# Housekeeping in the gated cross-attention and expert block: a size constant renamed, two semaphores dropped from the declarations, explicit waits on the gate scales added on two engines

A Trainium2 kernel in raw Bass, reviewed for correctness before it was run.

## The reference

~~~python
import numpy as np
import jax
import jax.numpy as jnp
def _softmax(x, axis=-1):
    return jax.nn.softmax(x, axis=axis)
def _gelu(x):
    return jax.nn.gelu(x, approximate=True)
def _silu(x):
    return jax.nn.silu(x)
def _sigmoid(x):
    return jax.nn.sigmoid(x)
def _layernorm(x, axis=-1, eps=1e-05):
    m = jnp.mean(x, axis=axis, keepdims=True)
    v = jnp.var(x, axis=axis, keepdims=True)
    return (x - m) / jnp.sqrt(v + eps)
def _scatter_add(tgt, idx, src, axis=0):
    return tgt.at[idx].add(src)
def _segment_sum(src, seg, n):
    return jax.ops.segment_sum(src, seg, n)
kernel_name = 'mk_flamingo_gated_d1_seqx_r4_d4fdd2'
def setup_inputs(seed: int=0):
    np.random.seed(seed)
    _w = jnp.asarray
    def _rec_inputs():
        import jax
        import jax.numpy as jnp
        _rk = jax.random.key(seed)
        x = 2.818e-05 + 1 * jax.random.normal(jax.random.fold_in(_rk, 1), (1, 2048, 256), jnp.float32)
        _lenS = 2048 - jax.random.randint(jax.random.fold_in(_rk, 7), (1,), 0, max(1, 2048 // 4) + 1, jnp.int32)
        _lenS2 = 1601 - jax.random.randint(jax.random.fold_in(_rk, 8), (1,), 0, max(1, 1601 // 4) + 1, jnp.int32)
        _ctx_1024P = jax.random.normal(jax.random.fold_in(_rk, 11), (1, 16, 256), jnp.float32)
        _ctx_1024c = jax.random.dirichlet(jax.random.fold_in(_rk, 511), 0.3 * jnp.ones((16,), jnp.float32), (1, 1601))
        _ctx_1024t = jnp.einsum('bsk,bkd->bsd', _ctx_1024c, _ctx_1024P)
        _ctx_1024t = _ctx_1024t * jax.lax.rsqrt(jnp.mean(jnp.square(_ctx_1024t)) + 1e-12) * 0.953939
        ctx_1024 = -0.000392918 + 0.999932 * (_ctx_1024t + 0.3 * jax.random.normal(jax.random.fold_in(_rk, 611), (1, 1601, 256), jnp.float32))
        _g = jax.random.normal(jax.random.fold_in(_rk, 9001), (2, 1), jnp.float32)
        _g = jnp.sign(_g) * jnp.maximum(jnp.abs(_g), 1.0) + (_g == 0) * 1.0
        g_xattn = _g[0]
        g_ffn = _g[1]
        return (x, ctx_1024, g_xattn, g_ffn)
    x, ctx_1024, g_xattn, g_ffn = _rec_inputs()
    def _L0_xattn_setup():
        import jax, jax.numpy as jnp
        import numpy as np
        key = jax.random.key(seed)
        k1, k2 = jax.random.split(key)
        B, S_ENC, S_DEC, D = (8, 512, 512, 256)
        enc_outputs = jax.random.normal(k1, (B, S_ENC, D), dtype=jnp.float32)
        dec_outputs = jax.random.normal(k2, (B, S_DEC, D), dtype=jnp.float32)
        return {'enc_outputs': enc_outputs, 'dec_outputs': dec_outputs}
    _L0_xattn_all = _L0_xattn_setup()
    _L0_xattn_in = {k: v for k, v in _L0_xattn_all.items() if k in ()}
    del _L0_xattn_all
    def _L0_ffn_setup():
        import jax, jax.numpy as jnp
        import numpy as np
        B, S, D, E, H, O = (4, 512, 256, 8, 512, 256)
        key = jax.random.key(seed)
        ks = jax.random.split(key, 8)
        sd = 1.0 / np.sqrt(D)
        sh = 1.0 / np.sqrt(H)
        return {'x': jax.random.normal(ks[0], (B, S, D), dtype=jnp.float32), 'gate_w': jax.random.uniform(ks[1], (D, E), jnp.float32, -sd, sd), 'gate_b': jax.random.uniform(ks[2], (E,), jnp.float32, -sd, sd), 'expert_w': jax.random.uniform(ks[3], (E, D, H), jnp.float32, -sd, sd), 'expert_b': jax.random.uniform(ks[4], (E, H), jnp.float32, -sd, sd), 'out_w': jax.random.uniform(ks[5], (H, O), jnp.float32, -sh, sh), 'out_b': jax.random.uniform(ks[6], (O,), jnp.float32, -sh, sh)}
    _L0_ffn_all = _L0_ffn_setup()
    _L0_ffn_in = {k: v for k, v in _L0_ffn_all.items() if k in ('gate_w', 'gate_b', 'expert_w', 'expert_b', 'out_w', 'out_b')}
    del _L0_ffn_all
    return {'x': x, 'ctx_1024': ctx_1024, 'g_xattn': g_xattn, 'g_ffn': g_ffn, 'L0_ffn_gate_w': _L0_ffn_in['gate_w'], 'L0_ffn_gate_b': _L0_ffn_in['gate_b'], 'L0_ffn_expert_w': _L0_ffn_in['expert_w'], 'L0_ffn_expert_b': _L0_ffn_in['expert_b'], 'L0_ffn_out_w': _L0_ffn_in['out_w'], 'L0_ffn_out_b': _L0_ffn_in['out_b']}
def reference(x, ctx_1024, g_xattn, g_ffn, L0_ffn_gate_w, L0_ffn_gate_b, L0_ffn_expert_w, L0_ffn_expert_b, L0_ffn_out_w, L0_ffn_out_b):
    import jax
    import jax.numpy as jnp
    def _L0_xattn_ref(enc_outputs, dec_outputs):
        import jax, jax.numpy as jnp
        import numpy as np
        a_t = jnp.einsum('bed,btd->bet', enc_outputs, dec_outputs)
        a_t = jax.nn.softmax(a_t, axis=-1)
        c_t = jnp.einsum('bet,bed->btd', a_t, enc_outputs)
        return c_t
    def _L0_ffn_ref(x, gate_w, gate_b, expert_w, expert_b, out_w, out_b):
        import jax, jax.numpy as jnp
        import numpy as np
        B, S, D, E, H, O = (4, 512, 256, 8, 512, 256)
        Bq, Sq, Dq = x.shape
        xt = x.reshape(-1, Dq)
        logits = xt @ gate_w + gate_b
        idx = jnp.argmax(logits, axis=-1)
        all_out = jnp.einsum('td,edh->teh', xt, expert_w) + expert_b[None]
        onehot = jax.nn.one_hot(idx, expert_w.shape[0], dtype=x.dtype)
        sel = jnp.einsum('te,teh->th', onehot, all_out)
        out = sel @ out_w + out_b
        return out.reshape(Bq, Sq, -1)
    x = x + jnp.tanh(g_xattn[0]) * _L0_xattn_ref(ctx_1024, _layernorm(x, axis=-1))
    x = x + jnp.tanh(g_ffn[0]) * _L0_ffn_ref(_layernorm(x, axis=-1), L0_ffn_gate_w, L0_ffn_gate_b, L0_ffn_expert_w, L0_ffn_expert_b, L0_ffn_out_w, L0_ffn_out_b)
    return x
_drawn_inputs = setup_inputs
def setup_inputs(seed=0):
    import zlib
    import numpy as np
    out = dict(_drawn_inputs(seed))
    spreads = {}
    factors = {'L0_ffn_expert_b': 6.845, 'L0_ffn_out_b': 5.484}
    for name, (base, spread) in spreads.items():
        noise = np.random.default_rng([zlib.crc32(name.encode()), seed]).standard_normal(out[name].shape)
        drawn = base * np.exp(spread * noise) if base else spread * noise
        out[name] = jnp.asarray(drawn.astype(out[name].dtype))
    for name, factor in factors.items():
        out[name] = (out[name] * factor).astype(out[name].dtype)
    return out
~~~

## The kernel before

This version passed the check below.

Parts that the change does not touch are left out, as marked.

~~~python
from contextlib import ExitStack
import concourse.bass as bass
from concourse import mybir
ALU = mybir.AluOpType
ACT = mybir.ActivationFunctionType
F32 = mybir.dt.float32
F16 = mybir.dt.float16
I32 = mybir.dt.int32
AX_X = mybir.AxisListType.X
P = 128
BANK = 512
LN2 = 0.6931471805599453
PROB_SHIFT = 10 * LN2
CTX_SCALE = 2.0 ** 16
C_UNSCALE = 2.0 ** -16
W_SCALE = 2.0 ** 8
M_SCALE = 2.0 ** -8
OUT_UNSCALE = 2.0 ** -8
EPS = 1e-5
def bass_flamingo_gated_block(
    nc: bass.Bass,
    x: bass.AP,
    ctx_rows: bass.AP,
    ctx_cols: bass.AP,
    g_xattn: bass.AP,
    g_ffn: bass.AP,
    gate_w: bass.AP,
    gate_b: bass.AP,
    expert_wt: bass.AP,
    expert_bt: bass.AP,
    out_w: bass.AP,
    out_b: bass.AP,
    out: bass.AP,
):
    _, T, D = x.shape
    S = ctx_rows.shape[1]
    NE, H, _ = expert_wt.shape
    O = out_w.shape[1]
    NT = T // P
    NS = -(-S // P)
    NF = S // P
    REST = S - NF * P
    SPARE = P - REST
    LEFT = REST - SPARE
    KD = D // P
    KH = H // P
    NC = T // BANK
    WS = 2
    NU = NE * KD
    WU = 4
    XG = 4
    NX = NT // XG
    POOL_T = T - BANK
    NSL = NT + NE - 1
    ROW = D + 3
    R_RS, R_NMR, R_ID = D, D + 1, D + 2
    ID_BITS = 3
    GROUP = 8
    NG_SLOT = -(-NSL // GROUP)
    NOBODY = 1 << 20
    REGION = P + T
    EMPTY0 = NE * REGION
    assert 0 < LEFT and REST + LEFT <= P
    assert KD == 2 and NC == 4 and NS == NF + 1 and NF % 2 == 0 and D == O == 256 and NE == 1 << ID_BITS
    def below(i, n):
        return isinstance(i, int) and i < n
    with ExitStack() as stack:
        def sb(name, shape, dt):
            return stack.enter_context(nc.sbuf_tensor(name, shape, dt))
        def sem(name):
            return stack.enter_context(nc.semaphore(name))
        xr = sb("xr", [P, NT, ROW], F32)
        xt = xr[:, :, 0:D]
        xr_id = xr[:, :, :].bitcast(I32)[:, :, R_ID]
        ctx = sb("ctx", [P, NS, D], F32)
        prob = sb("prob", [P, 2, T], F32)
        ynorm = prob[:, :, :].rearrange("p b (t d) -> p (b t) d", d=D)
        wT = prob[:, :, :].rearrange("p b t -> p (b t)").bitcast(F16)[:, 0:WU * 2 * KH * P].rearrange(
            "p (u s c d) -> p u s c d", u=WU, s=2, c=KH)
        yT_hi = sb("yT_hi", [P, KD, T], F16)
        yT_lo = sb("yT_lo", [P, KD, T], F16)
        fold_hi, fold_lo = yT_hi, yT_lo
        cT_hi = sb("cT_hi", [P, NS, D], F16)
        cT_lo = sb("cT_lo", [P, NS, D], F16)
        ctxn_hi, ctxn_lo = cT_hi, cT_lo
        p_hi = sb("p_hi", [P, NS, T], F16)
        p_lo = sb("p_lo", [P, NS, T], F16)
        ow = p_lo[:, NF, :].bitcast(F32).rearrange("p (c o) -> p c o", c=KH)
        wT_late = [p[:, NF - KH:NF, :] for p in (p_hi, p_lo)]
        srt = p_lo[:, :, :].rearrange("p j t -> p (j t)")[:, 0:NSL * ROW * 2].bitcast(F32).rearrange("p (s w) -> p s w", w=ROW)
        srt_id = p_lo[:, :, :].rearrange("p j t -> p (j t)")[:, 0:NSL * ROW * 2].bitcast(I32).rearrange("p (s w) -> p s w", w=ROW)
        bias2 = p_hi[0:2, 0, 0:NE * O]
        assert NSL * ROW * 2 <= (NF - KH) * T and NU - WU <= NT and NU == NT
# ... lines 94 to 99 left out
        bias_f = late[0:NE, 8 * D:9 * D]
        bias_hl = late[0:NE, 9 * D:10 * D].bitcast(F16).rearrange("e (s o) -> e s o", s=2)
        rest = 10 * D
        full = late[:, rest:rest + NE * NT].rearrange("p (e n) -> p e n", e=NE)
        before = late[:, rest + NE * NT:rest + NE * (NT + NE)].rearrange("p (e f) -> p e f", e=NE)
        rest += NE * (NT + NE)
        ended, begun, where = [late[:, rest + n * NSL * NE:rest + (n + 1) * NSL * NE].rearrange("p (s e) -> p s e", e=NE)
                               for n in range(3)]
        empty = sb("empty", [P, ROW], F32)
        empty_id = empty[:, :].bitcast(I32)[:, R_ID:R_ID + 1]
        ow_hi = sb("ow_hi", [P, KH, O], F16)
        ow_lo = sb("ow_lo", [P, KH, O], F16)
        eb = sb("eb", [P, KH, NE], F32)
        eb_hi = sb("eb_hi", [P, KH, NE], F16)
        eb_lo = sb("eb_lo", [P, KH, NE], F16)
        ob = sb("ob", [NE, O], F32)
        gw = sb("gw", [P, KD, NE], F32)
        gw_hi = sb("gw_hi", [P, KD, NE], F16)
        gw_lo = sb("gw_lo", [P, KD, NE], F16)
        gb = sb("gb", [P, NE], F32)
        gates = sb("gates", [P, 2], F32)
        tgates = sb("tgates", [P, 2], F32)
        gscale = sb("gscale", [P, 3], F32)
        ctxn_rest = sb("ctxn_rest", [P, D], F16)
        ctxn = sb("ctxn", [P, D], F32)
        ident = sb("ident", [P, P], F32)
        ones16 = sb("ones16", [P, P], F16)
        lower16 = sb("lower16", [P, P], F16)
        desc = sb("desc", [P, NE], F32)
        count_i = sb("count_i", [P, NSL], I32)
        first_i = sb("first_i", [P, NE], I32)
        where_i = sb("where_i", [P, NSL, NE], I32)
        first = sb("first", [P, NE], F32)
        where0 = sb("where0", [P, NSL, NE], F32)
        id_unit = sb("id_unit", [P, NG_SLOT, GROUP], F32)
        slots = sb("slots", [P, NSL], F32)
        thr = sb("thr", [P, NT], F32)
        earlier = sb("earlier", [P, NE, NE], F32)
        eps = sb("eps", [P, 1], F32)
        spare = sb("spare", [P, 2], F32)
        held = sb("held", [P, 1], F32)
        stat6 = sb("stat6", [P, NT, 6], F32)
        stat2 = sb("stat2", [P, NT, 2], F32)
        sd = sb("sd", [P, NT], F32)
        rs = sb("rs", [P, NT], F32)
        newt = sb("newt", [P, NT], F32)
        nmr = sb("nmr", [P, NT], F32)
        cmax = sb("cmax", [P, NC], F32)
        smax = sb("smax", [P, NS], F32)
        nbias = sb("nbias", [P, NS], F32)
        zsum = sb("zsum", [P, NS], F32)
        rz = sb("rz", [P, NS], F32)
        bstat6 = sb("bstat6", [P, 2, 6], F32)
        bstat2 = sb("bstat2", [P, 2, 2], F32)
        bsd = sb("bsd", [P, 2], F32)
        lg = sb("lg", [P, NE], F32)
        lmax = sb("lmax", [P, 1], F32)
        wsel = sb("wsel", [P, NE], F32)
        wmax = sb("wmax", [P, 1], F32)
        onehot = sb("onehot", [P, NT, NE], F16)
        seen = sb("seen", [P, NT + 1, NE], F16)
        placing = sb("placing", [P, NE], F32)
        place = sb("place", [P, NT], I32)
        tiles = sb("tiles", [P, NE], F32)
        start = sb("start", [P, NE], F32)
        end = sb("end", [P, NE], F32)
        slot_f = sb("slot_f", [P, NSL], F32)
        slot_id = sb("slot_id", [P, NG_SLOT, GROUP], F32)
        slot_ids = sb("slot_ids", [P, NG_SLOT], I32)
        end_row = sb("end_row", [P, NE], F32)
        slot_row = sb("slot_row", [P, NSL], I32)
        ps = stack.enter_context(nc.psum_tensor("ps", [P, 8, BANK], F32))
        C_BANKS, FOLD_BANKS, T_BANKS, G_BANK, R_BANK, BIAS_BANK = (7, 5), (2, 3, 4, 7), (6, 0), 1, 0, 4
        logits_ps = ps[:, G_BANK, 0:NE]
        rank_ps = ps[:, R_BANK, 0:NE]
        count_ps = ps[:, G_BANK, NE:2 * NE]
        sorted_rows = nc.dram_tensor("sorted_rows", [NE * REGION + P, ROW], F32, kind="Internal").ap()
        def sems(text):
            return [sem(name) for name in text.split()]
        x_first = sem("x_first")
        x_loaded = [sem(f"x_loaded{g}") for g in range(NX)]
        ctxT_loaded = [sem(f"ctxT_loaded{g}") for g in range(3)]
        ew_loaded = [sem(f"ew_loaded{w}") for w in range(WS)]
        slot_loaded = [sem(f"slot_loaded{s}") for s in range(NSL)]
        ctx_loaded, small_loaded, ow_loaded, bias_loaded, bias_spread = sems(
            "ctx_loaded small_loaded ow_loaded bias_loaded bias_spread")
        emptied, sorted_out, padded, out_stored = sems("emptied sorted_out padded out_stored")
        ident_zeroed, eps_ready, ident_ready, consts_ready, empty_ready, iota_done = sems(
            "ident_zeroed eps_ready ident_ready consts_ready empty_ready iota_done")
        stat6_done, stat2_done, sd_ready, rs_done, nmr_done, y_act, y_dve, y_pool = sems(
            "stat6_done stat2_done sd_ready rs_done nmr_done y_act y_dve y_pool")
        tr_ready, tr_hi_done, tr_lo_done, cT_hi_done, cT_ready = sems(
            "tr_ready tr_hi_done tr_lo_done cT_hi_done cT_ready")
        tanh_done, gscale_ready, w_scaled, w_hi_done, w_ready = sems("tanh_done gscale_ready w_scaled w_hi_done w_ready")
        chunk_ready, cmax_done = sems("chunk_ready cmax_done")
        scores_ready, smax_done, nbias_ready, exp_done, p_hi_ready, p_lo_ready, p_lo_pool_ready = sems(
            "scores_ready smax_done nbias_ready exp_done p_hi_ready p_lo_ready p_lo_pool_ready")
        rz_ready, ctxn_done, ctxn_hi_done, ctxn_ready = sems("rz_ready ctxn_done ctxn_hi_done ctxn_ready")
        bias_acc, bias_step, rest_ready = sems("bias_acc bias_step rest_ready")
        wT_scaled, wT_hi_done, wT_lo_done, fold_ready, fold_hi_done, fold_lo_done = sems(
            "wT_scaled wT_hi_done wT_lo_done fold_ready fold_hi_done fold_lo_done")
        c_ready, x1_done, b6_done, b2_done, bsd_ready, brs_done, bnmr_ready = sems(
            "c_ready x1_done b6_done b2_done bsd_ready brs_done bnmr_ready")
        y2_ready, y2T_ready, y2T_hi_done, y2T_lo_done = sems("y2_ready y2T_ready y2T_hi_done y2T_lo_done")
        logits_ready, lg_done, lmax_done, wsel_done, wmax_done, onehot_ready, seen_ready = sems(
            "logits_ready lg_done lmax_done wsel_done wmax_done onehot_ready seen_ready")
        rank_ready, place_added, place_masked, place_ready = sems("rank_ready place_added place_masked place_ready")
        counts_ready, route_step, slot_ids_ready, slot_row_ready = sems(
            "counts_ready route_step slot_ids_ready slot_row_ready")
        z_act, z_dve, zT_ready, zT_hi_done, zT_lo_done, o_ready, o_done = sems(
            "z_act z_dve zT_ready zT_hi_done zT_lo_done o_ready o_done")
        x_view = x.rearrange("a (p i) d -> p (a i) d", i=NT)
        out_rows = out.rearrange("a t d -> (a t) d")
        ctx_full = ctx_rows[:, 0:NF * P, :].rearrange("a (j p) d -> p (a j) d", p=P)
        ctx_rest = ctx_rows[0, NF * P:S, :]
        ctxT_view = ctx_cols.rearrange("(k p) s -> p k s", p=P)
        CT_CUTS = (0, 2 * P, 8 * P, S)
        def group_io(n):
            src = ps[:, 6 + n % 2, :].rearrange("p (k c) -> p k c", k=KD)
            return src, [t[:, :, 2 * n * P:2 * (n + 1) * P] for t in (yT_hi, yT_lo)]
        NG = NT // 2
        def weights(n, part):
            return wT[:, n, part, :, :] if below(n, WU) else wT_late[part][:, :, bass.ds((n - WU) * P, P)]
        block = stack.enter_context(nc.Block())
        @block.sync
        def _(sp):
# ... lines 226 to 258 left out
            for e in range(NE + 1):
                sp.dma_start(sorted_rows[e * REGION:e * REGION + P, :], empty[:, :]).then_inc(padded, 16)
            sp.wait_ge(bias_step, 4)
            sp.wait_ge(c_ready, NT)
# ... lines 263 to 265 left out
            sp.wait_ge(slot_row_ready, 1)
            sp.wait_ge(sorted_out, 16 * NT)
            sp.wait_ge(padded, 16 * (NE + 1))
            for s in range(NSL):
                row = nc.sync.value_load(slot_row[0:1, s:s + 1], min_val=0, max_val=EMPTY0)
                sp.dma_start(srt[:, s, :], sorted_rows[bass.ds(row, P), :]).then_inc(slot_loaded[s], 16)
            sp.wait_ge(out_stored, 16 * NSL)
        @block.gpsimd
        def _(pool):
# ... lines 275 to 285 left out
            def norm_tiles(g):
                pool.wait_ge(nmr_done, g + 1)
                for i in range(XG * g + 2, XG * (g + 1)):
                    nc.gpsimd.tensor_scalar(ynorm[:, i, :], xt[:, i, :], rs[:, i:i + 1], nmr[:, i:i + 1],
                                            ALU.mult, ALU.add).then_inc(y_pool, 1)
            pool.wait_ge(ctxT_loaded[0], 16)
            split_columns(0, P)
# ... lines 293 to 314 left out
            def constants():
# ... lines 316 to 334 left out
                for e in range(NE):
                    nc.gpsimd.memset(desc[:, e:e + 1], float(NE - e)).then_inc(consts_ready, 1)
                for n in range(GROUP):
                    nc.gpsimd.memset(id_unit[:, :, n:n + 1], float(1 << ID_BITS * n)).then_inc(consts_ready, 1)
                nc.gpsimd.memset(slot_id[:, :, :], 0.0).then_inc(consts_ready, 1)
                nc.gpsimd.iota(xr_id, pattern=[[1, NT]], base=0, channel_multiplier=NT).then_inc(consts_ready, 1)
            def split_weight(n, whole, hi, lo):
# ... lines 342 to 379 left out
            def scatter(i):
                pool.wait_ge(place_ready, i + 1)
                pool.wait_ge(bnmr_ready, i + 1)
                nc.gpsimd.indirect_dma_start(sorted_rows, bass.IndirectOffsetOnAxis(ap=place[:, i:i + 1], axis=0),
                                             xr[:, i, :], None).then_inc(sorted_out, 16)
            for n in range(NU):
                weight_low(n)
# ... lines 387 to 390 left out
            for s in range(NSL):
                pool.wait_ge(o_done, s + 1)
                nc.gpsimd.indirect_dma_start(out_rows, bass.IndirectOffsetOnAxis(ap=srt_id[:, s, R_ID:R_ID + 1], axis=0),
                                             srt[:, s, 0:D], None, bounds_check=T - 1, oob_is_err=False).then_inc(out_stored, 16)
        @block.scalar
        def _(act):
            act.dma_start(ctxT[:, :, 0:CT_CUTS[1]], ctxT_view[:, :, 0:CT_CUTS[1]]).then_inc(ctxT_loaded[0], 16)
            act.wait_ge(eps_ready, 1)
            nc.scalar.activation(spare[:, 0:1], eps[:, 0:1], ACT.Sqrt)
            def root(g):
                act.wait_ge(stat2_done, XG * (g + 1))
                nc.scalar.activation(sd[:, XG * g:XG * (g + 1)], stat2[:, XG * g:XG * (g + 1), 1], ACT.Sqrt,
                                     bias=eps[:, 0:1]).then_inc(sd_ready, 1)
            def norm_tiles(g):
                act.wait_ge(nmr_done, g + 1)
                for i in range(XG * g, XG * g + 2):
                    nc.scalar.activation(ynorm[:, i, :], xt[:, i, :], ACT.Identity, bias=nmr[:, i:i + 1],
                                         scale=rs[:, i:i + 1]).then_inc(y_act, 1)
            def group_high(n):
                src, (hi, _) = group_io(n)
                act.wait_ge(tr_ready, n + 1)
                nc.scalar.activation(hi, src, ACT.Copy).then_inc(tr_hi_done, 1)
            root(0)
            norm_tiles(0)
            root(1)
            for g in range(NX):
# ... lines 417 to 420 left out
                if g + 1 < NX:
                    norm_tiles(g + 1)
            act.wait_ge(small_loaded, 80)
            nc.scalar.activation(tgates[:, :], gates[:, :], ACT.Tanh).then_inc(tanh_done, 1)
            def softmax(j, b, r):
                act.wait_ge(nbias_ready, j + 1)
                if not below(j, 2):
                    act.wait_ge(p_lo_ready, j - 1)
                    act.wait_ge(p_lo_pool_ready, j - 1)
                nc.scalar.activation(prob[0:r, b, :], ps[0:r, 4 * b:4 * b + 4, :].rearrange("p a c -> p (a c)"), ACT.Exp,
                                     bias=nbias[0:r, bass.ds(j, 1)], accum_out=zsum[0:r, bass.ds(j, 1)]).then_inc(exp_done, 1)
                act.wait_ge(exp_done, j + 1)
                nc.scalar.activation(p_hi[0:r, bass.ds(j, 1), :].rearrange("p a t -> p (a t)"), prob[0:r, b, :],
                                     ACT.Copy).then_inc(p_hi_ready, 1)
            softmax(0, 0, P)
            softmax(1, 1, P)
            with act.Fori(1, NF // 2) as h:
                softmax(2 * h, 0, P)
                softmax(2 * h + 1, 1, P)
            act.wait_ge(w_ready, KH)
            softmax(NF, 0, REST)
            nc.scalar.activation(spare[:, 1:2], eps[:, 0:1], ACT.Sqrt)
            def weight_high(n, slot, k, uses):
                act.wait_ge(ew_loaded[slot], 16 * uses)
                if not below(n, WU):
                    act.wait_ge(c_ready, n - WU + 1)
                nc.scalar.activation(weights(n, 0), ew[:, slot, :, k * P:(k + 1) * P], ACT.Copy,
                                     scale=W_SCALE).then_inc(wT_hi_done, 1)
            def fold_hi_copy(n):
                e, k = n // KD, n % KD
                act.wait_ge(fold_ready, n + 1)
                nc.scalar.activation(fold_hi[:, k, e * O:(e + 1) * O], ps[:, FOLD_BANKS[n % 4], 0:O], ACT.Copy,
                                     scale=gscale[:, 1:2]).then_inc(fold_hi_done, 1)
            def y2T_out(i, b):
                act.wait_ge(y2T_ready, i + 1)
                if not below(i, 2):
                    act.wait_ge(logits_ready, i - 1)
                nc.scalar.activation(y2T[:, b, 0, :, :], ps[:, T_BANKS[0], 0:D].rearrange("p (k t) -> p k t", k=KD),
                                     ACT.Copy).then_inc(y2T_hi_done, 1)
            def norm2(i, b):
                act.wait_ge(b2_done, i + 1)
                nc.scalar.activation(bsd[:, b:b + 1], bstat2[:, b, 1:2], ACT.Sqrt, bias=eps[:, 0:1]).then_inc(bsd_ready, 1)
                act.wait_ge(bnmr_ready, i + 1)
                if not below(i, 2):
                    act.wait_ge(y2T_ready, i - 1)
                row = xr[:, bass.ds(i, 1), :].rearrange("p a d -> p (a d)")
                nc.scalar.activation(y2[:, b, :], row[:, 0:D], ACT.Identity, bias=row[:, R_NMR:R_NMR + 1],
                                     scale=row[:, R_RS:R_RS + 1]).then_inc(y2_ready, 1)
            def slot_norm(s):
                act.wait_ge(slot_loaded[s], 16)
                if s >= 4:
                    act.wait_ge(zT_ready, s - 3)
                nc.scalar.activation(y2[:, s % 4, :], srt[:, s, 0:D], ACT.Identity, bias=srt[:, s, R_NMR:R_NMR + 1],
                                     scale=srt[:, s, R_RS:R_RS + 1]).then_inc(z_act, 1)
            def slot_hi(s):
                act.wait_ge(zT_ready, s + 1)
                if s >= 4:
                    act.wait_ge(o_ready, s - 3)
                nc.scalar.activation(y2T[:, s % 4, 0, :, :], ps[:, T_BANKS[s % 2], 0:D].rearrange("p (k t) -> p k t", k=KD),
                                     ACT.Copy).then_inc(zT_hi_done, 1)
            act.wait_ge(ctxn_done, NS)
            act.wait_ge(p_lo_ready, NS)
            act.wait_ge(p_lo_pool_ready, NS)
            def step(s, u):
                y2T_out(s - 1, 1 - u)
                norm2(s, u)
            norm2(0, 0)
            norm2(1, 1)
            y2T_out(0, 0)
            weight_high(0, 0, 0, 1)
            weight_high(1, 0, 1, 1)
            step(2, 0)
            weight_high(2, 1, 0, 1)
            step(3, 1)
            weight_high(3, 1, 1, 1)
            with act.Fori(1, NT // 4) as h:
                for m in range(4):
                    step(4 * h + m, m % 2)
                    weight_high(4 * h + m, m // KD, m % KD, h + 1)
            for n in range(3):
                fold_hi_copy(n)
            y2T_out(NT - 1, 1)
            for n in range(3, NU - 2):
                fold_hi_copy(n)
                if 11 <= n < 13:
                    slot_norm(2 * (n - 11))
            slot_hi(0)
            slot_hi(1)
            fold_hi_copy(NU - 2)
            fold_hi_copy(NU - 1)
            slot_norm(4)
            for s in range(2, NSL):
                slot_hi(s)
                if s % 2 == 0 and s + 4 < NSL:
                    slot_norm(s + 4)
        @block.vector
        def _(dve):
            def aggregate(g):
                dve.wait_ge(stat6_done, XG * (g + 1))
                for i in range(XG * g, XG * (g + 1)):
                    nc.vector.bn_aggr(stat2[:, i, :], stat6[:, i, :]).then_inc(stat2_done, 1)
            def scale(g):
                w = slice(XG * g, XG * (g + 1))
                m = 5 * g
                def statistic(h):
                    if g + 1 < NX:
                        i = XG * (g + 1) + h
                        nc.vector.bn_stats(stat6[:, i, :], xt[:, i, :]).then_inc(stat6_done, 1)
                dve.wait_ge(sd_ready, g + 1)
                nc.vector.reciprocal(rs[:, w], sd[:, w]).then_inc(rs_done, 1)
                if g + 1 < NX:
                    dve.wait_ge(x_loaded[g + 1], 16)
                statistic(0)
                dve.wait_ge(rs_done, m + 1)
                nc.vector.tensor_tensor(newt[:, w], rs[:, w], rs[:, w], ALU.mult).then_inc(rs_done, 1)
                statistic(1)
                dve.wait_ge(rs_done, m + 2)
                nc.vector.scalar_tensor_tensor(out=newt[:, w], in0=stat2[:, w, 1], scalar=EPS, in1=newt[:, w],
                                               op0=ALU.add, op1=ALU.mult).then_inc(rs_done, 1)
                statistic(2)
                dve.wait_ge(rs_done, m + 3)
                nc.vector.tensor_scalar(newt[:, w], newt[:, w], -0.5, 1.5, ALU.mult, ALU.add).then_inc(rs_done, 1)
                statistic(3)
                dve.wait_ge(rs_done, m + 4)
                nc.vector.tensor_tensor(rs[:, w], rs[:, w], newt[:, w], ALU.mult).then_inc(rs_done, 1)
                if g + 1 < NX:
                    aggregate(g + 1)
                dve.wait_ge(rs_done, m + 5)
                nc.vector.scalar_tensor_tensor(out=nmr[:, w], in0=stat2[:, w, 0], scalar=-1.0, in1=rs[:, w],
                                               op0=ALU.mult, op1=ALU.mult).then_inc(nmr_done, 1)
            def group_low(n):
                src, (hi, lo) = group_io(n)
# ... lines 553 to 555 left out
            for i in range(XG):
                if i == 2:
                    dve.wait_ge(x_loaded[0], 16)
                nc.vector.bn_stats(stat6[:, i, :], xt[:, i, :]).then_inc(stat6_done, 1)
            aggregate(0)
            for g in range(NX):
# ... lines 562 to 567 left out
                nc.vector.tensor_reduce(cmax[:, c:c + 1], ps[:, c, :], AX_X, ALU.max).then_inc(cmax_done, 1)
            chunk_max(0)
            chunk_max(1)
            group_low(NG - 2)
            group_low(NG - 1)
            chunk_max(2)
            chunk_max(3)
            dve.wait_ge(cmax_done, NC)
            nc.vector.tensor_reduce(smax[:, 0:1], cmax[:, :], AX_X, ALU.max).then_inc(smax_done, 1)
            dve.wait_ge(smax_done, 1)
            nc.vector.tensor_scalar(nbias[:, 0:1], smax[:, 0:1], -1.0, PROB_SHIFT, ALU.mult, ALU.add).then_inc(nbias_ready, 1)
            dve.wait_ge(tanh_done, 1)
            for n, (col, scale) in enumerate(((0, CTX_SCALE), (1, M_SCALE), (1, W_SCALE))):
                nc.vector.tensor_scalar(gscale[:, n:n + 1], tgates[:, col:col + 1], scale, None, ALU.mult).then_inc(gscale_ready, 1)
            def row_max(j, b, r):
                dve.wait_ge(scores_ready, j)
                c = bass.ds(j, 1)
                nc.vector.tensor_reduce(smax[0:r, c], ps[0:r, 4 * b:4 * b + 4, :].rearrange("p a c -> p (a c)"), AX_X,
                                        ALU.max).then_inc(smax_done, 1)
                dve.wait_ge(smax_done, j + 1)
                nc.vector.tensor_scalar(nbias[0:r, c], smax[0:r, c], -1.0, PROB_SHIFT, ALU.mult, ALU.add).then_inc(nbias_ready, 1)
            def split_prob(j, b, r):
                c = bass.ds(j, 1)
                dve.wait_ge(exp_done, j + 1)
                nc.vector.reciprocal(rz[0:r, c], zsum[0:r, c]).then_inc(rz_ready, 1)
                dve.wait_ge(rz_ready, j + 1)
                if not below(j, 1):
                    dve.wait_ge(ctxn_ready, j)
                nc.vector.tensor_scalar(ctxn[0:r, :], ctx[0:r, c, :].rearrange("p a d -> p (a d)"), rz[0:r, c],
                                        gscale[0:r, 0:1], ALU.mult, ALU.mult).then_inc(ctxn_done, 1)
                dve.wait_ge(p_hi_ready, j + 1)
                nc.vector.tensor_tensor(p_lo[0:r, c, 0:POOL_T].rearrange("p a t -> p (a t)"), prob[0:r, b, 0:POOL_T],
                                        p_hi[0:r, c, 0:POOL_T].rearrange("p a t -> p (a t)"), ALU.subtract).then_inc(p_lo_ready, 1)
            row_max(1, 1, P)
            dve.wait_ge(ctx_loaded, 32)
            split_prob(0, 0, P)
            with dve.Fori(1, NF // 2) as h:
                j = 2 * h
                row_max(j, 0, P)
                split_prob(j - 1, 1, P)
                row_max(j + 1, 1, P)
                split_prob(j, 0, P)
            row_max(NF, 0, REST)
            split_prob(NF - 1, 1, P)
            split_prob(NF, 0, REST)
            def fold_lo_part(n):
                e, k = n // KD, n % KD
                dve.wait_ge(fold_hi_done, n + 1)
                w = slice(e * O, (e + 1) * O)
                nc.vector.scalar_tensor_tensor(out=fold_lo[:, k, w], in0=ps[:, FOLD_BANKS[n % 4], 0:O], scalar=gscale[:, 1:2],
                                               in1=fold_hi[:, k, w], op0=ALU.mult, op1=ALU.subtract).then_inc(fold_lo_done, 1)
            def folded_bias():
                dve.wait_ge(ctxn_done, NS)
                dve.wait_ge(bias_acc, 1)
                dve.wait_ge(bias_loaded, 16)
                nc.vector.scalar_tensor_tensor(out=bias_f, in0=ps[0:NE, BIAS_BANK, 0:O], scalar=C_UNSCALE, in1=ob[:, :],
                                               op0=ALU.mult, op1=ALU.add).then_inc(bias_step, 1)
                dve.wait_ge(bias_step, 1)
                nc.vector.tensor_scalar(bias_f, bias_f, gscale[0:NE, 2:3], None, ALU.mult).then_inc(bias_step, 1)
                dve.wait_ge(bias_step, 2)
                nc.vector.tensor_copy(bias_hl[:, 0, :], bias_f).then_inc(bias_step, 1)
                dve.wait_ge(bias_step, 3)
                nc.vector.tensor_tensor(bias_hl[:, 1, :], bias_f, bias_hl[:, 0, :], ALU.subtract).then_inc(bias_step, 1)
            def choose(i):
                last = not below(i, 1)
                dve.wait_ge(logits_ready, i + 1)
                nc.vector.tensor_tensor(lg[:, :], logits_ps, gb[:, :], ALU.add).then_inc(lg_done, 1)
                if last:
                    place_add(i - 1)
# ... lines 637 to 686 left out
            def route():
# ... lines 688 to 728 left out
                wait()
                flat = slot_id[:, :, :].rearrange("p g n -> p (g n)")[:, 0:NSL]
                units = id_unit[:, :, :].rearrange("p g n -> p (g n)")[:, 0:NSL]
                done(nc.vector.scalar_tensor_tensor(out=flat, in0=slot_f[:, :], scalar=float(NE - 1), in1=units,
                                                    op0=ALU.min, op1=ALU.mult))
                fold_lo_part(9)
                wait()
                with nc.allow_low_precision(reason="whole numbers of 24 bits"):
                    nc.vector.tensor_reduce(slot_ids[:, :], slot_id[:, :, :], AX_X, ALU.add).then_inc(slot_ids_ready, 1)
                fold_lo_part(10)
            def slot_norm(s):
# ... lines 740 to 764 left out
            y2T_low(0, 0)
            dve.wait_ge(consts_ready, 8 + NE + GROUP + 1)
            dve.wait_ge(w_ready, KH + 3)
            residual(2, 0)
# ... lines 769 to 803 left out
        def _(pe):
            def transposes(n):
# ... lines 806 to 810 left out
                if n % 2 == 0:
                    pe.wait_ge(y_act, 2 * g + 2)
                else:
                    pe.wait_ge(y_pool, 2 * g + 2)
                for k in range(KD):
                    for h in range(2):
# ... lines 817 to 931 left out
            EARLY = NF - 1
# ... lines 933 to 974 left out
            y2_transposes(NT - 1, 1)
            ranks(NT - 2)
            pe.wait_ge(x1_done, NT - 1)
            fold_products(3)
            logits(NT - 1, 1)
            fold_products(4)
            fold_products(5)
            ranks(NT - 1)
            counts()
            for n in range(6, NU - 2):
                fold_products(n)
            def slot_transposes(s):
                pe.wait_ge(z_dve if s % 2 else z_act, s // 2 + 1)
                if s >= 2:
                    pe.wait_ge(zT_lo_done, s - 1)
                for k in range(KD):
                    ins = nc.tensor.transpose(ps[:, T_BANKS[s % 2], k * P:(k + 1) * P], y2[:, s % 4, k * P:(k + 1) * P], ident[:, :])
                ins.then_inc(zT_ready, 1)
            def slot_products(s):
                off = ((ids[s // GROUP] >> (ID_BITS * (s % GROUP))) & (NE - 1)) * O
                if s >= 2:
                    pe.wait_ge(o_done, s - 1)
                dst = ps[:, C_BANKS[s % 2], 0:O]
                nc.tensor.matmul(dst, ones16[0:2, :], bias2[:, bass.ds(off, O)], start=True, stop=False)
                pe.wait_ge(zT_lo_done, s + 1)
                m = 0
                for k in range(KD):
                    for part, other in ((0, fold_hi), (0, fold_lo), (1, fold_hi)):
                        ins = nc.tensor.matmul(dst, y2T[:, s % 4, part, k, :], other[:, k, bass.ds(off, O)],
                                               start=False, stop=m == 3 * KD - 1)
                        m += 1
                ins.then_inc(o_ready, 1)
            pe.wait_ge(slot_ids_ready, 1)
            ids = [nc.tensor.value_load(slot_ids[0:1, g:g + 1], min_val=0, max_val=(1 << ID_BITS * GROUP) - 1)
                   for g in range(NG_SLOT)]
            slot_transposes(0)
            slot_transposes(1)
            fold_products(NU - 2)
            fold_products(NU - 1)
            slot_transposes(2)
            slot_transposes(3)
            pe.wait_ge(fold_hi_done, NU)
            pe.wait_ge(fold_lo_done, NU)
            pe.wait_ge(bias_spread, 32)
            for s in range(4, NSL):
                slot_products(s - 4)
                slot_transposes(s)
            for s in range(NSL - 4, NSL):
                slot_products(s)
_INS = [('x', None), ('ctx_1024', None), ('ctx_1024', (2, 1, 0)), ('g_xattn', None), ('g_ffn', None), ('L0_ffn_gate_w', None),
        ('L0_ffn_gate_b', None), ('L0_ffn_expert_w', (0, 2, 1)), ('L0_ffn_expert_b', (1, 0)), ('L0_ffn_out_w', None),
        ('L0_ffn_out_b', None)]
_OUTS = [((1, 2048, 256), 'float32')]
def kernel(**inputs):
    import numpy as _np
    import concourse.bacc as _bacc
    from concourse import mybir as _mybir
    from concourse.bass_utils import run_bass_kernel_spmd as _run
    nc = _bacc.Bacc("TRN2", target_bir_lowering=False, num_devices=1)
    arrays, args = {}, []
    for name, order in _INS:
        a = _np.asarray(inputs[name])
        if order is not None:
            a = a.transpose(order)
            name = name + "_t"
        a = _np.ascontiguousarray(a)
        if name == "ctx_1024_t":
            a = a.reshape(a.shape[0:2])
        arrays[f"in_{name}_dram"] = a
        args.append(nc.dram_tensor(f"in_{name}_dram", a.shape, _mybir.dt.from_np(a.dtype), kind="ExternalInput").ap())
    for i, (shape, dtype) in enumerate(_OUTS):
        dt = _mybir.dt.from_np(_np.dtype(dtype))
        args.append(nc.dram_tensor(f"out_{i}_dram", shape, dt, kind="ExternalOutput").ap())
# ... lines 1048 to 1052 left out
~~~

## The change

The change tidies the kernel without altering its arithmetic. The count of packed slot-id words gets a clearer name, `WORDS`, and two semaphores that no engine uses any more are no longer allocated. ScalarE and VectorE now wait explicitly for the three `gscale` columns before the first instructions that take them as per-partition scalars. The ordering of those reads is then stated where they occur, and does not rest on other chains of waits.

~~~diff
--- before.py
+++ after.py
@@ -55,9 +55,9 @@
     ROW = D + 3
     R_RS, R_NMR, R_ID = D, D + 1, D + 2
     ID_BITS = 3
     GROUP = 8
-    NG_SLOT = -(-NSL // GROUP)
+    WORDS = -(-NSL // GROUP)
     NOBODY = 1 << 20
     REGION = P + T
     EMPTY0 = NE * REGION
     assert 0 < LEFT and REST + LEFT <= P
@@ -130,9 +130,9 @@
         first_i = sb("first_i", [P, NE], I32)
         where_i = sb("where_i", [P, NSL, NE], I32)
         first = sb("first", [P, NE], F32)
         where0 = sb("where0", [P, NSL, NE], F32)
-        id_unit = sb("id_unit", [P, NG_SLOT, GROUP], F32)
+        id_unit = sb("id_unit", [P, WORDS, GROUP], F32)
         slots = sb("slots", [P, NSL], F32)
         thr = sb("thr", [P, NT], F32)
         earlier = sb("earlier", [P, NE, NE], F32)
         eps = sb("eps", [P, 1], F32)
@@ -163,10 +163,10 @@
         tiles = sb("tiles", [P, NE], F32)
         start = sb("start", [P, NE], F32)
         end = sb("end", [P, NE], F32)
         slot_f = sb("slot_f", [P, NSL], F32)
-        slot_id = sb("slot_id", [P, NG_SLOT, GROUP], F32)
-        slot_ids = sb("slot_ids", [P, NG_SLOT], I32)
+        slot_id = sb("slot_id", [P, WORDS, GROUP], F32)
+        slot_ids = sb("slot_ids", [P, WORDS], I32)
         end_row = sb("end_row", [P, NE], F32)
         slot_row = sb("slot_row", [P, NSL], I32)
         ps = stack.enter_context(nc.psum_tensor("ps", [P, 8, BANK], F32))
         C_BANKS, FOLD_BANKS, T_BANKS, G_BANK, R_BANK, BIAS_BANK = (7, 5), (2, 3, 4, 7), (6, 0), 1, 0, 4
@@ -182,13 +182,13 @@
         ew_loaded = [sem(f"ew_loaded{w}") for w in range(WS)]
         slot_loaded = [sem(f"slot_loaded{s}") for s in range(NSL)]
         ctx_loaded, small_loaded, ow_loaded, bias_loaded, bias_spread = sems(
             "ctx_loaded small_loaded ow_loaded bias_loaded bias_spread")
-        emptied, sorted_out, padded, out_stored = sems("emptied sorted_out padded out_stored")
+        sorted_out, padded, out_stored = sems("sorted_out padded out_stored")
         ident_zeroed, eps_ready, ident_ready, consts_ready, empty_ready, iota_done = sems(
             "ident_zeroed eps_ready ident_ready consts_ready empty_ready iota_done")
-        stat6_done, stat2_done, sd_ready, rs_done, nmr_done, y_act, y_dve, y_pool = sems(
-            "stat6_done stat2_done sd_ready rs_done nmr_done y_act y_dve y_pool")
+        stat6_done, stat2_done, sd_ready, rs_done, nmr_done, y_act, y_pool = sems(
+            "stat6_done stat2_done sd_ready rs_done nmr_done y_act y_pool")
         tr_ready, tr_hi_done, tr_lo_done, cT_hi_done, cT_ready = sems(
             "tr_ready tr_hi_done tr_lo_done cT_hi_done cT_ready")
         tanh_done, gscale_ready, w_scaled, w_hi_done, w_ready = sems("tanh_done gscale_ready w_scaled w_hi_done w_ready")
         chunk_ready, cmax_done = sems("chunk_ready cmax_done")
@@ -496,8 +496,9 @@
             with act.Fori(1, NT // 4) as h:
                 for m in range(4):
                     step(4 * h + m, m % 2)
                     weight_high(4 * h + m, m // KD, m % KD, h + 1)
+            act.wait_ge(gscale_ready, 3)
             for n in range(3):
                 fold_hi_copy(n)
             y2T_out(NT - 1, 1)
             for n in range(3, NU - 2):
@@ -598,8 +599,9 @@
                 dve.wait_ge(p_hi_ready, j + 1)
                 nc.vector.tensor_tensor(p_lo[0:r, c, 0:POOL_T].rearrange("p a t -> p (a t)"), prob[0:r, b, 0:POOL_T],
                                         p_hi[0:r, c, 0:POOL_T].rearrange("p a t -> p (a t)"), ALU.subtract).then_inc(p_lo_ready, 1)
             row_max(1, 1, P)
+            dve.wait_ge(gscale_ready, 3)
             dve.wait_ge(ctx_loaded, 32)
             split_prob(0, 0, P)
             with dve.Fori(1, NF // 2) as h:
                 j = 2 * h
@@ -1005,9 +1007,9 @@
                         m += 1
                 ins.then_inc(o_ready, 1)
             pe.wait_ge(slot_ids_ready, 1)
             ids = [nc.tensor.value_load(slot_ids[0:1, g:g + 1], min_val=0, max_val=(1 << ID_BITS * GROUP) - 1)
-                   for g in range(NG_SLOT)]
+                   for g in range(WORDS)]
             slot_transposes(0)
             slot_transposes(1)
             fold_products(NU - 2)
             fold_products(NU - 1)
~~~

## The check

The check is the build for the chip, then a run in the instruction-level simulator with its race detector on. The run must end, and the outputs must be finite and agree with the reference within bounds. The ways it can end:

A. it passes
B. a data race: two accesses to the same memory (SBUF, PSUM or DRAM) that nothing orders, a PSUM bank conflict among them
C. a semaphore race: a wait that different increments can meet, or an increment or clear that is not ordered with a wait and can change what the wait sees
D. deadlock or hang: instructions wait on each other for ever, whether the build finds the cycle, the simulator stops, or the run times out
E. NaN or inf turns up in an output or on the way
F. wrong values: finite, but they differ from the reference by more than the check allows
G. a read of memory that was never written or still holds another tile's data, or an access out of bounds
H. the build refuses the kernel: no space, an operand or instruction that the hardware rules do not allow, or a check of the builder such as low-precision accumulation
I. the chip stops the program with an error

## The review, before the run

**New waits on `gscale_ready`.** The only visible producer is the VectorE loop over three (column, scale) pairs. Each `tensor_scalar` into `gscale[:, n:n + 1]` ends in `.then_inc(gscale_ready, 1)`. The loop is plain Python and runs once, so the final value is exactly 3. Both new waits ask for 3, which only the completion of all three columns can meet. All increments come from one engine in order, and no clear is visible.

**VectorE deadlock.** `dve.wait_ge(gscale_ready, 3)` follows `row_max(1, 1, P)`, and the three producers come before that call on the same queue. They need `tanh_done`, on which VectorE already waited. ScalarE raises it after `small_loaded`, before its softmax work. The wait sits before the `Fori`, so it runs once. No new cycle appears.

**ScalarE deadlock.** `act.wait_ge(gscale_ready, 3)` sits after the `Fori(1, NT // 4)` loop and before the first `fold_hi_copy`. By then ScalarE has passed `act.wait_ge(ctxn_done, NS)`. VectorE's first `ctxn_done` increment is in `split_prob(0, 0, P)`, after the three scale writes. The count is therefore already 3 when ScalarE arrives.

**Readers of `gscale`.**
- `split_prob` takes `gscale[0:r, 0:1]` as a pointer scalar. The Trainium skill's VectorE page says the pipeline drain does not make a same-engine read-after-write safe, so a semaphore wait is the right tool.
- `fold_hi_copy` takes `gscale[:, 1:2]` as its ScalarE scale, now behind the new wait.
- `fold_lo_part` and `folded_bias` read columns 1 and 2 on VectorE, later in program order than the new VectorE wait.

The waits only add ordering edges, so they cannot create a data race that the earlier version lacked.

**Rename.** `NSL = 16 + 8 - 1 = 23` and `GROUP = 8`, so `WORDS = 3`, the same value as before. `id_unit`, `slot_id`, `slot_ids` and the `ids` comprehension on TensorE all use the new name. Shapes are unchanged at [128, 3, 8] and [128, 3]. The flattened slices `[:, 0:NSL]` take 23 of 24 elements. `slot_id` is still zeroed on GpSimd before `route`, so the spare element is defined.

**Dropped semaphores.** The unpack counts match: three names for `sorted_out padded out_stored`, seven for the list ending in `y_act y_pool`. The normalised tiles come from ScalarE (`XG * g` to `XG * g + 2`) and GpSimd (`XG * g + 2` to `XG * (g + 1)`). Together they cover all four tiles of each group, and TensorE waits on `y_act` or `y_pool`. No VectorE producer is left for `y_dve`. The padding writes increment `padded`, and the loads wait for `16 * (NE + 1)`, nine DMAs at 16 each. The visible code has no role for `emptied`. Two fewer semaphores only ease the limit on semaphores.

**Unchanged parts.** PSUM banks, matmul flags, the Fori trip counts, the scatter and gather through `sorted_rows`, the slot buffers and all numerics are the same as in the version that passed. No operand, dtype or access pattern changes.

**Least trusted place.** The hidden line ranges deserve the least trust. A leftover `NG_SLOT`, `y_dve` or `emptied` there, for instance in the SyncE lines before the padding loop or in the hidden part of `route`, would raise a NameError while the kernel is built. The visible producers and consumers are complete without those names, so this is unlikely. A second producer of `gscale_ready` in a hidden line could blur the count, but nothing visible calls for one.

Chances: A 95%, B 1%, C 1%, D 0.5%, E 0.2%, F 0.5%, G 0.3%, H 1.3%, I 0.2%.

Forecast: A

## The result

The version passed the check.

## Which parts matter

Each of these was run through the same check:

- the change without its part at lines 186 to 190 (from `emptied, sorted_out, padded, out_stored = sems("emptied sorted_out pad`) of the kernel before: passed the check
- the change without its part at lines 500 to 500 (from `for n in range(3):`) of the kernel before: passed the check

## Why

The version passes. The change alters no arithmetic, and the two new waits ask only for a count that is always reached.

**The VectorE wait.** `dve.wait_ge(gscale_ready, 3)` stands after the loop that writes the three columns of `gscale`, on the same queue. Each pass of that loop ends in `.then_inc(gscale_ready, 1)`. There are three (column, scale) pairs, so the count ends at 3. The loop needs only `tanh_done`, for which VectorE has already waited. The wait lies before `with dve.Fori(1, NF // 2) as h:`, so it runs once. Two slips would have hung it (not run):
- asking for 4;
- placing the wait ahead of the producing loop, where VectorE would wait for its own later instructions.

**The ScalarE wait.** `act.wait_ge(gscale_ready, 3)` precedes the first `fold_hi_copy`, which reads `gscale[:, 1:2]` as its scale. ScalarE has by then passed `act.wait_ge(ctxn_done, NS)`. The visible increments of `ctxn_done` come from `split_prob` on VectorE, and the first call now stands behind VectorE's own wait for 3. The ScalarE wait is therefore already met when it is reached. Had it been placed before the Tanh instruction (not run), ScalarE would have waited on `gscale_ready`. VectorE, the holder, would have stood earlier in its own queue at `dve.wait_ge(tanh_done, 1)`, which only that later Tanh can release. Both would stop.

**Need for the waits.** The change without the ScalarE wait passed, and the kernel before, which has neither wait, passed too. For this check neither is a repair. A chain that already orders the reads is visible. On VectorE, `row_max(1, 1, P)` comes after the `gscale` writes and before `split_prob(0, 0, P)`, and it waits on `smax_done` raised by a VectorE instruction issued after those writes. On ScalarE, the wait on `ctxn_done` does the same work.

**The dropped semaphores.** `emptied` and `y_dve` leave both the name lists and the unpacked targets. The target counts, three and seven, match the strings. The engine bodies execute as Python while the kernel is built, so a remaining use on that path would have stopped the build; the pass shows there is none. The run that kept both declarations passed as well, so two idle semaphores do no harm here. Dropping a name from only one side of the unpacking would have failed at the build (not run).

The normalised tiles do not need `y_dve`. In each group of four, ScalarE writes two and raises `y_act`, GpSimd writes two and raises `y_pool`, and TensorE waits for `2 * g + 2` on one of them.

**The rename.** `NSL` is 16 + 8 - 1 = 23 and `GROUP` is 8, so `WORDS` is 3, as `NG_SLOT` was. The three tensors and the `ids` list keep their sizes. A missed use of the old name would have been a build error, and the pass excludes one.

**Not settled.** No run takes out the VectorE wait alone while keeping the ScalarE one. The runs also do not show which earlier edge the race detector relied on in the version without either wait; the chain through `smax_done` is a reading of the code.

## On a chip

The Trainium skill's VectorE page reports stale reads on trn2 when a VectorE instruction's per-partition scalar was written by the instruction just before it with no semaphore between, and says that a semaphore or one intervening VectorE instruction removes them. The explicit wait on `gscale_ready` meets that rule directly, and the `row_max` instructions between writer and reader do so as well. No chip run is shown, so timing and the behaviour of the unchanged parts on hardware stay open.

## The review in hindsight

The forecast was right. The step that decided it was counting the producers of `gscale_ready` (three increments from one loop that runs once) and showing that VectorE issues them before its own new wait and before the `ctxn_done` increments that ScalarE awaits ahead of its new wait. It also saw that `act.wait_ge(ctxn_done, NS)` already covers the ScalarE reader, which agrees with the run that left the ScalarE wait out and passed.

One point stayed unstated. The review called the semaphore wait "the right tool" for `split_prob`, but did not say that the earlier version was already ordered through `smax_done` in `row_max(1, 1, P)`, so a reader could take the VectorE wait for a repair. The doubt it kept, a leftover `NG_SLOT`, `y_dve` or `emptied`, was a fair one, since the lines concerned are left out above; the passing build closed it.

## What to carry to other kernels

When a wait is added, count the increments that can reach it and check that no producer whose increment that count needs, and nothing such a producer waits for, directly or through other engines, stands behind the wait in the waiting engine's order. When a semaphore or a constant is removed or renamed, match the unpacked targets against the names and look for remaining uses; the build runs the engine bodies and exposes a leftover use of a removed name on the path that executes. An explicit wait beside an existing chain of waits may be redundant: a run with it left out shows whether the check needs it, not whether a chip does.
